# A change to a kernel

A Trainium2 kernel in Tile for eight cores. Each change is traced through the code before it is run; then its result is given, and at the end why.

## The inputs

From the reference program:

~~~python
kernel_name = 'mk_seq_preln_d1_jaxref_r8_e61fa3'
~~~

The reference program's inputs, by name, type and shape, before any split over the cores:

~~~text
L0_attn_chunk: bfloat16 [16, 512, 128]
L0_attn_Wq: bfloat16 [128, 128]
L0_attn_bq: bfloat16 [128]
L0_attn_Wk: bfloat16 [128, 128]
L0_attn_bk: bfloat16 [128]
L0_attn_Wv: bfloat16 [128, 128]
L0_attn_bv: bfloat16 [128]
L0_attn_Wo: bfloat16 [128, 128]
L0_attn_bo: bfloat16 [128]
L0_ffn_gate_w: bfloat16 [8, 128]
L0_ffn_gate_b: bfloat16 [8]
L0_ffn_w1: bfloat16 [8, 256, 128]
L0_ffn_b1: bfloat16 [8, 256]
L0_ffn_w3: bfloat16 [8, 256, 128]
L0_ffn_b3: bfloat16 [8, 256]
L0_ffn_w2: bfloat16 [8, 128, 128]
L0_ffn_b2: bfloat16 [8, 128]
L0_ffn_sw1: bfloat16 [256, 128]
L0_ffn_sb1: bfloat16 [256]
L0_ffn_sw3: bfloat16 [256, 128]
L0_ffn_sb3: bfloat16 [256]
L0_ffn_sw2: bfloat16 [128, 128]
L0_ffn_sb2: bfloat16 [128]
~~~

## The kernel

This version passes the check below.

~~~python
import concourse.bass as bass
from concourse import mybir
from concourse.dve_ops import TENSOR_MUL_SAT
BF = mybir.dt.bfloat16
F32 = mybir.dt.float32
A = mybir.AluOpType
F = mybir.ActivationFunctionType
AX = mybir.AxisListType
ALL = ("core_a", "core_b", "hbm")
ALPHA = 1.702
LIMIT = 7.0
def input_shard_spec():
    s = {"L0_attn_chunk": (ALL, None, None)}
    for n in ("w1", "w3", "w2"):
        s["L0_ffn_" + n] = (ALL, None, None)
    for n in ("b1", "b3"):
        s["L0_ffn_" + n] = (ALL, None)
    return s
def kernel(tc, ins, outs):
    nc = tc.nc
    out = outs[0]
    a = {k[len("L0_attn_"):]: v for k, v in ins.items() if k.startswith("L0_attn_")}
    f = {k[len("L0_ffn_"):]: v for k, v in ins.items() if k.startswith("L0_ffn_")}
    x = a["chunk"]
    NB = 2
    with tc.tile_pool(name="const", bufs=1) as cp, \
         tc.tile_pool(name="moe", bufs=5) as mp, \
         tc.tile_pool(name="psb", bufs=3, space=bass.MemoryType.PSUM) as pb, \
         tc.tile_pool(name="pss", bufs=2, space=bass.MemoryType.PSUM) as pss:
        def col(t):
            return t[:].unsqueeze(1)
        ident = cp.tile([128, 128], BF, name="ident")
        nc.gpsimd.memset(ident[:], 1.0)
        nc.gpsimd.affine_select(out=ident[:], in_=ident[:], compare_op=A.is_equal, fill=0.0, base=0,
                                pattern=[[-1, 128]], channel_multiplier=1)
        ones = cp.tile([2, 512], BF, name="ones")
        nc.vector.memset(ones[:], 1.0)
        neg1 = cp.tile([128, 1], F32, name="neg1")
        nc.vector.memset(neg1[:], -1.0)
        nhalf = cp.tile([128, 4], F32, name="nhalf")
        nc.vector.memset(nhalf[:], -0.5)
        warm = cp.tile([128, 1], F32, name="warm")
        nc.scalar.activation(warm[:], neg1[:], F.Exp)
        brow = cp.tile([2, 2, 128], BF, name="brow")
        nc.vector.memset(brow[:], 1.0)
        xs = [cp.tile([128, 4, 128], BF, name=f"x{b}") for b in range(NB)]
        wa = cp.tile([128, 4, 128], BF, name="wa")
        bvc = cp.tile([128, 1], BF, name="bvc")
        bob = cp.tile([128, 128], BF, name="bob")
        we = cp.tile([128, 2, 5, 128], BF, name="we")
        be = cp.tile([128, 2, 4], BF, name="be")
        gw = cp.tile([8, 128], BF, name="gw")
        gb = cp.tile([128, 8], BF, name="gb")
        b2 = cp.tile([9, 128], BF, name="b2")
        nc.sync.dma_start(out=xs[0][:], in_=x[0].rearrange("(p c) d -> p c d", c=4))
        nc.scalar.dma_start(out=wa[:, 1], in_=a["Wk"][:, :])
        nc.sync.dma_start(out=wa[:, 0], in_=a["Wq"][:, :])
        nc.sync.dma_start(out=brow[0:1, 0], in_=a["bq"][:].unsqueeze(0))
        nc.sync.dma_start(out=brow[0:1, 1], in_=a["bk"][:].unsqueeze(0))
        nc.gpsimd.dma_start(out=wa[:, 3], in_=a["Wo"][:, :])
        nc.gpsimd.dma_start(out=wa[:, 2], in_=a["Wv"][:, :])
        nc.sync.dma_start(out=xs[1][:], in_=x[1].rearrange("(p c) d -> p c d", c=4))
        nc.gpsimd.dma_start(out=bvc[:], in_=col(a["bv"]))
        nc.gpsimd.dma_start(out=bob[:], in_=a["bo"][:].partition_broadcast(128))
        nc.sync.dma_start(out=we[:, 0, 0:2], in_=f["w1"][0].rearrange("(p t) d -> p t d", t=2))
        nc.sync.dma_start(out=we[:, 0, 2:4], in_=f["w3"][0].rearrange("(p t) d -> p t d", t=2))
        nc.sync.dma_start(out=we[:, 0, 4], in_=f["w2"][0])
        nc.sync.dma_start(out=be[:, 0, 0:2], in_=f["b1"][0].rearrange("(p t) -> p t", t=2))
        nc.sync.dma_start(out=be[:, 0, 2:4], in_=f["b3"][0].rearrange("(p t) -> p t", t=2))
        nc.sync.dma_start(out=we[:, 1, 0:2], in_=f["sw1"][:, :].rearrange("(p t) d -> p t d", t=2))
        nc.sync.dma_start(out=we[:, 1, 2:4], in_=f["sw3"][:, :].rearrange("(p t) d -> p t d", t=2))
        nc.sync.dma_start(out=we[:, 1, 4], in_=f["sw2"][:, :])
        nc.sync.dma_start(out=be[:, 1, 0:2], in_=f["sb1"][:].rearrange("(p t) -> p t", t=2))
        nc.sync.dma_start(out=be[:, 1, 2:4], in_=f["sb3"][:].rearrange("(p t) -> p t", t=2))
        nc.sync.dma_start(out=gw[:], in_=f["gate_w"][:, :])
        nc.sync.dma_start(out=gb[:], in_=f["gate_b"][:].partition_broadcast(128))
        nc.sync.dma_start(out=b2[0:8, :], in_=f["b2"][:, :])
        nc.sync.dma_start(out=b2[8:9, :], in_=f["sb2"][:].unsqueeze(0))
        mask = cp.tile([128, 4, 128], BF, name="mask")
        nc.gpsimd.memset(mask[:], 1.0)
        nc.gpsimd.affine_select(out=mask[:], in_=mask[:], compare_op=A.is_ge, fill=0.0, base=0,
                                pattern=[[0, 4], [1, 128]], channel_multiplier=-1)
        asb, vps, xn2 = [], [], []
        for b in range(NB):
            t = cp.tile([128, 4, 512], BF, name=f"asb{b}")
            for j in range(1, 4):
                nc.gpsimd.memset(t[:, j, 0:128 * j], 0.0)
            asb.append(t)
            t = cp.tile([128, 4, 129], BF, name=f"vp{b}")
            nc.gpsimd.memset(t[:, :, 128:129], 1.0)
            vps.append(t)
            t = cp.tile([128, 4, 128], BF, name=f"xn2{b}")
            nc.gpsimd.memset(t[:, :, 127:128], 1.0)
            xn2.append(t)
        cws = []
        for b in range(NB):
            t = cp.tile([128, 4, 9], BF, name=f"cw{b}")
            nc.gpsimd.memset(t[:, :, 8:9], 1.0)
            cws.append(t)
        def transpose_to(dst, srcs, scale=None, eng="act"):
            n = len(srcs)
            pt = pss.tile([128, n, 128], BF, name="pt", tag="s")
            for i, s in enumerate(srcs):
                k = s.shape[0]
                nc.tensor.transpose(pt[:, i, 0:k], s, ident[0:k, 0:k])
            k = srcs[0].shape[0]
            if eng == "act":
                if scale is None:
                    nc.scalar.copy(dst, pt[:, :, 0:k])
                else:
                    nc.scalar.mul(dst, pt[:, :, 0:k], scale)
            else:
                nc.vector.tensor_copy(dst, pt[:, :, 0:k])
        wqkT = cp.tile([128, 2, 128], BF, name="wqkT")
        woT = cp.tile([128, 1, 128], BF, name="woT")
        wvoT = cp.tile([128, 128], BF, name="wvoT")
        bvo = cp.tile([1, 128], BF, name="bvo")
        gwT = cp.tile([128, 1, 8], BF, name="gwT")
        wx = cp.tile([128, 2, 4, 128], BF, name="wx")
        wT = cp.tile([128, 2, 5, 128], BF, name="wT")
        wall = cp.tile([128, 8, 640], BF, name="wall")
        def attn_prep():
            transpose_to(wqkT[:], [wa[:, 0], wa[:, 1]])
            transpose_to(woT[:], [wa[:, 3]])
            pvo = pss.tile([128, 2, 128], F32, name="pvo", tag="s")
            nc.tensor.matmul(pvo[:, 0], wa[:, 2], woT[:, 0], start=True, stop=True, skip_group_check=True)
            nc.tensor.matmul(pvo[0:1, 1], bvc[:], woT[:, 0], start=True, stop=True, skip_group_check=True)
            nc.scalar.copy(wvoT[:], pvo[:, 0])
            nc.scalar.copy(bvo[:], pvo[0:1, 1])
        def expert_prep(i):
            nc.gpsimd.tensor_tensor(wx[:, i, :, 0:127], we[:, i, 0:4, 0:127],
                                    we[:, i, 0:4, 127:128].to_broadcast([128, 4, 127]), A.subtract)
            nc.gpsimd.tensor_copy(wx[:, i, :, 127], be[:, i])
            yield
            transpose_to(wT[:, i, 0:4], [wx[:, i, k] for k in range(4)])
            transpose_to(wT[:, i, 4:5], [we[:, i, 4]], scale=1.0 / ALPHA)
            if i == 0:
                mine = wT[:, 0].rearrange("p k f -> p (k f)")
                with tc.collective(replica_groups=[list(range(8))], shared_outs=[wall[:]], sems=1) as cc:
                    (recv,) = cc.sems
                    inc = cc.remote_dma_broadcast_einops(wall[:], mine, remote_sem=recv, repeat="R p f -> S p R f")
                    cc.wait_inc(recv, inc, acquire=[wall[:]])
            yield
        def gate_prep():
            gwa = cp.tile([8, 1, 128], BF, name="gwa")
            nc.gpsimd.tensor_tensor(gwa[:, 0, 0:127], gw[:, 0:127], gw[:, 127:128].to_broadcast([8, 127]), A.subtract)
            nc.gpsimd.memset(gwa[:, 0, 127:128], 0.0)
            transpose_to(gwT[:], [gwa[:, 0]])
        def wexp(e, k):
            if e == 8:
                return wT[:, 1, k]
            return wall[:, e, 128 * k:128 * k + 128]
        def layernorm(dst, src, tag, width, pool):
            st = cp.tile([128, 4, 6], F32, name="st" + tag)
            mv = cp.tile([128, 4, 2], F32, name="mv" + tag)
            for c in range(4):
                nc.vector.bn_stats(st[:, c], src[:, c])
            for c in range(4):
                nc.vector.bn_aggr(mv[:, c], st[:, c])
            rs = cp.tile([128, 4], F32, name="rs" + tag)
            nc.vector.tensor_scalar(rs[:], mv[:, :, 1], 1e-5, None, A.add)
            nc.gpsimd.tensor_tensor(rs[:], rs[:], nhalf[:], A.pow)
            if pool:
                tmp = cp.tile([128, 4, 128], F32, name="lt" + tag)
                nc.gpsimd.tensor_tensor(tmp[:], src[:], mv[:, :, 0:1].to_broadcast([128, 4, 128]), A.subtract)
                nc.gpsimd.tensor_tensor(dst[:, :, 0:width], tmp[:, :, 0:width],
                                        rs[:].unsqueeze(2).to_broadcast([128, 4, width]), A.mult)
            else:
                for c in range(4):
                    nc.vector.tensor_scalar(dst[:, c, 0:width], src[:, c, 0:width], mv[:, c, 0:1], rs[:, c:c + 1],
                                            A.subtract, A.mult)
        x1s, xT2s, cwbs, cwTs = [None] * 2, [None] * 2, [None] * 2, [None] * 2
        last_exp = []
        def attention(b):
            xn1 = cp.tile([128, 4, 128], BF, name=f"xn1{b}")
            layernorm(xn1, xs[b], f"a{b}", 128, b == 1)
            yield
            xb = cp.tile([128, 4, 128], F32, name=f"xb{b}")
            nc.gpsimd.tensor_tensor(xb[:], xs[b][:], bob[:].unsqueeze(1).to_broadcast([128, 4, 128]), A.add)
            pt = pss.tile([128, 4, 128], BF, name="pt1", tag="s")
            for c in range(4):
                nc.tensor.transpose(pt[:, c], xn1[:, c], ident[:])
            xT = cp.tile([128, 512], BF, name=f"xT{b}")
            nc.scalar.copy(xT[:].rearrange("d (p c) -> d c p", c=4), pt[:])
            yield
            z = pb.tile([128, 2, 512], F32, name="z", tag="b")
            for i in range(2):
                nc.tensor.matmul(z[:, i], brow[:, i], ones[:], start=True, stop=False)
                nc.tensor.matmul(z[:, i], wqkT[:, i], xT[:], start=False, stop=True)
            ez = cp.tile([128, 2, 512], BF, name=f"ez{b}")
            nc.scalar.activation(ez[:], z[:], F.Exp, bias=neg1[:])
            qk = cp.tile([128, 2, 512], BF, name=f"qk{b}")
            nc.vector.scalar_tensor_tensor(qk[:], z[:], 1.0, ez[:], A.max, A.min)
            yield
            pv = pss.tile([128, 4, 128], F32, name="pv", tag="s")
            for j in range(4):
                nc.tensor.matmul(pv[:, j], ones[0:1, 0:128], bvo[:], start=True, stop=False, skip_group_check=True)
                nc.tensor.matmul(pv[:, j], xT[:, 128 * j:128 * j + 128], wvoT[:], start=False, stop=True,
                                 skip_group_check=True)
            nc.scalar.copy(vps[b][:, :, 0:128], pv[:])
            yield
            pd = pss.tile([128, 4, 128], F32, name="pd", tag="s")
            for j in range(4):
                nc.tensor.matmul(pd[:, j], qk[:, 1, 128 * j:128 * j + 128], qk[:, 0, 128 * j:128 * j + 128],
                                 start=True, stop=True, skip_group_check=True)
            po2 = pb.tile([128, 2, 512], F32, name="po2", tag="b")
            offs = [po2[:, 0, 0:384], po2[:, 1, 0:256], po2[:, 1, 256:384]]
            for j in range(3):
                nc.tensor.matmul(offs[j], qk[:, 1, 128 * j:128 * j + 128], qk[:, 0, 128 * j + 128:512],
                                 start=True, stop=True, skip_group_check=True)
            diag = asb[b][:].rearrange("s j t -> s (j t)")
            diag = bass.AP(diag.tensor, diag.offset, [list(diag.ap[0]), [640, 4], [1, 128]])
            nc.vector.tensor_tensor(diag, pd[:], mask[:], A.mult)
            for j in range(3):
                nc.scalar.copy(asb[b][:, j, 128 * j + 128:512], offs[j])
            yield
            po = pb.tile([128, 4, 256], F32, name="po", tag="b")
            av = asb[b][:].rearrange("s j (p c) -> s j c p", c=4)
            for c in range(4):
                for j in range(4):
                    nc.tensor.matmul(po[:, c, 0:129], av[:, j, c], vps[b][:, j], start=(j == 0), stop=(j == 3),
                                     skip_group_check=True)
            rd = cp.tile([128, 4], F32, name=f"rd{b}")
            nc.vector.tensor_scalar(rd[:], po[:, :, 128], 1e-6, None, A.add)
            nc.vector.reciprocal(rd[:], rd[:])
            x1 = cp.tile([128, 4, 128], F32, name=f"x1{b}")
            for c in range(4):
                nc.vector.scalar_tensor_tensor(x1[:, c], po[:, c, 0:128], rd[:, c:c + 1], xb[:, c], A.mult, A.add)
            x1s[b] = x1
            yield
            layernorm(xn2[b], x1, f"b{b}", 127, b == 1)
            pt = pss.tile([128, 4, 128], BF, name="pt2", tag="s")
            for c in range(4):
                nc.tensor.transpose(pt[:, c], xn2[b][:, c], ident[:])
            xT2 = cp.tile([128, 512], BF, name=f"xT2{b}")
            nc.scalar.copy(xT2[:].rearrange("d (c p) -> d c p", c=4), pt[:])
            xT2s[b] = xT2
            yield
            pg = pss.tile([128, 4, 8], F32, name="pg", tag="s")
            for c in range(4):
                nc.tensor.matmul(pg[:, c], xT2[:, 128 * c:128 * c + 128], gwT[:, 0], start=True, stop=True,
                                 skip_group_check=True)
            mx = cp.tile([128, 4], F32, name=f"mx{b}")
            nc.vector.tensor_reduce(mx[:], pg[:], AX.X, A.max)
            sc = cp.tile([128, 4, 8], F32, name=f"sc{b}")
            nc.vector.tensor_tensor(sc[:], pg[:], mx[:].unsqueeze(2).to_broadcast([128, 4, 8]), A.subtract)
            last_exp.append(nc.scalar.activation(sc[:], sc[:], F.Exp))
            sm = cp.tile([128, 4], F32, name=f"sm{b}")
            nc.vector.tensor_reduce(sm[:], sc[:], AX.X, A.add)
            nc.vector.reciprocal(sm[:], sm[:])
            nc.vector.tensor_tensor(sc[:], sc[:], sm[:].unsqueeze(2).to_broadcast([128, 4, 8]), A.mult)
            bi = cp.tile([128, 4, 8], F32, name=f"bi{b}")
            nc.vector.tensor_tensor(bi[:], sc[:], gb[:].unsqueeze(1).to_broadcast([128, 4, 8]), A.add)
            m8 = cp.tile([128, 4, 8], F32, name=f"m8{b}")
            for c in range(4):
                nc.vector.max(m8[:, c], bi[:, c])
            nc.vector.tensor_tensor(bi[:], bi[:], m8[:, :, 1:2].to_broadcast([128, 4, 8]), A.is_ge)
            cw = cws[b]
            nc.vector.tensor_tensor(cw[:, :, 0:8], bi[:], sc[:], A.mult)
            yield
            pc = pss.tile([128, 4, 128], BF, name="pc", tag="s")
            for c in range(4):
                nc.tensor.transpose(pc[0:9, c], cw[:, c], ident[:])
            cwT = cp.tile([9, 512], BF, name=f"cwT{b}")
            nc.scalar.copy(cwT[:].rearrange("e (c p) -> e c p", c=4), pc[0:9])
            cwTs[b] = cwT
            cwd = nc.dram_tensor(f"cwd{b}", [8, 512], BF)
            nc.sync.dma_start(out=cwd[:, :], in_=cwT[0:8, :])
            cwb = cp.tile([128, 8, 512], BF, name=f"cwb{b}")
            nc.sync.dma_start(out=cwb[:].rearrange("p e t -> p (e t)"),
                              in_=cwd[:, :].flatten().partition_broadcast(128))
            cwbs[b] = cwb
            yield
        def step(g, n=1):
            for _ in range(n):
                next(g, None)
        a0, a1 = attention(0), attention(1)
        p0, p1 = expert_prep(0), expert_prep(1)
        step(a0)
        attn_prep()
        step(a0, 2)
        step(a1, 1)
        step(p0, 1)
        step(a0, 2)
        step(p0, 1)
        step(a1, 2)
        step(a0, 1)
        step(p1, 2)
        gate_prep()
        step(a1, 2)
        step(a0, 1)
        step(a1, 1)
        step(a0, 1)
        step(a0, 20)
        step(a1, 20)
        def unit(b, y, q, experts, first):
            n = 512 // len(experts)
            lo = 256 * q
            h1 = pb.tile([128, 2, 512], F32, name="h1", tag="b")
            h3 = pb.tile([128, 2, 512], F32, name="h3", tag="b")
            rhs = xT2s[b][:, lo:lo + n]
            for w0, h in ((0, h1), (2, h3)):
                for k in range(2):
                    for i, e in enumerate(experts):
                        nc.tensor.matmul(h[:, k, n * i:n * i + n], wexp(e, w0 + k), rhs, start=True, stop=True,
                                         skip_group_check=True)
            t1 = mp.tile([128, 2, 512], BF, name="t1")
            nc.scalar.copy(t1[:], h1[:])
            gl = mp.tile([128, 2, 512], BF, name="gl")
            nc.vector.custom_op(TENSOR_MUL_SAT, out=gl[:], in0=h3[:], in1=t1[:], s0=LIMIT, s1=-3.0e38)
            s = mp.tile([128, 512], BF, name="s")
            nc.scalar.activation(s[:], gl[:, 0], F.Silu, scale=ALPHA)
            if experts[0] < 8:
                sd = mp.tile([128, 512], BF, name="sd")
                e0 = experts[0]
                nc.gpsimd.tensor_tensor(sd[:].rearrange("p (e t) -> p e t", t=n), s[:].rearrange("p (e t) -> p e t", t=n),
                                        cwbs[b][:, e0:e0 + len(experts), lo:lo + n], A.mult)
            else:
                sd = s
            nc.vector.tensor_scalar(gl[:, 1], gl[:, 1], -LIMIT, 1.0, A.max, A.add)
            at = mp.tile([128, 512], BF, name="at")
            nc.vector.tensor_tensor(at[:], sd[:], gl[:, 1], A.mult)
            for i, e in enumerate(experts):
                for c in range(n // 128):
                    nc.tensor.matmul(y[:, lo // 128 + c], at[:, n * i + 128 * c:n * i + 128 * c + 128], wexp(e, 4),
                                     start=(first and c == 0), stop=False, skip_group_check=True)
        def finish(b, y, c0, c1):
            for c in range(c0, c1):
                nc.tensor.matmul(y[:, c], cwTs[b][:, 128 * c:128 * c + 128], b2[:], start=False, stop=True,
                                 skip_group_check=True)
            n = 128 * (c1 - c0)
            yo = cp.tile([128, n], BF, name=f"yo{b}{c0}")
            nc.vector.tensor_tensor(yo[:].rearrange("p (c d) -> p c d", d=128), y[:, c0:c1], x1s[b][:, c0:c1], A.add)
            every = cp.tile([128, 8, n], BF, name=f"every{b}{c0}")
            with tc.collective(replica_groups=[list(range(8))], shared_outs=[every[:]], sems=1) as cc:
                (recv,) = cc.sems
                inc = cc.remote_dma_broadcast_einops(every[:], yo[:], remote_sem=recv, repeat="R p f -> S p R f")
                cc.wait_inc(recv, inc, acquire=[every[:]])
            ov = out[:, :, :].rearrange("(r b) (p c) d -> b p r c d", b=2, c=4)
            nc.sync.dma_start(out=ov[b][:, :, c0:c1], in_=every[:].rearrange("p r (c d) -> p r c d", d=128))
        for b in range(NB):
            y = pss.tile([128, 4, 128], F32, name=f"y{b}", tag="s")
            unit(b, y, 0, [8], True)
            for q in range(2):
                for e in range(0, 8, 2):
                    unit(b, y, q, [e, e + 1], False)
                if b == 1:
                    finish(b, y, 2 * q, 2 * q + 2)
            if b == 0:
                finish(b, y, 0, 4)
~~~

## The check

Each version is built for the chip and then run in the instruction-level simulator with its race detector on. The run must end, and the outputs must be finite and agree with the reference within bounds. A version can fail by a data race, a semaphore race, a deadlock, NaN or inf, wrong values, a read of memory that it has not written, or a refusal by the build. The simulator fills memory that was never written with NaN and refuses most reads of bytes that still belong to an earlier tile. Tile gives a tile its slot at its first write; tiles of one tag take their slots in the order in which the code first writes them, while other ready work may be reordered; a deadlock over slots is found when the kernel is built.

## Change 1, to the kernel above

~~~diff
--- before.py
+++ after.py
@@ -25,8 +25,9 @@
     NB = 2
     with tc.tile_pool(name="const", bufs=1) as cp, \
          tc.tile_pool(name="moe", bufs=5) as mp, \
-         tc.tile_pool(name="psb", bufs=3, space=bass.MemoryType.PSUM) as pb, \
-         tc.tile_pool(name="pss", bufs=2, space=bass.MemoryType.PSUM) as pss:
+         tc.tile_pool(name="psb", bufs=2, space=bass.MemoryType.PSUM) as pb, \
+         tc.tile_pool(name="pss", bufs=3, space=bass.MemoryType.PSUM) as pss, \
+         tc.tile_pool(name="psy", bufs=2, space=bass.MemoryType.PSUM) as py:
         def col(t):
             return t[:].unsqueeze(1)
         ident = cp.tile([128, 128], BF, name="ident")
@@ -37,8 +38,9 @@
         nc.vector.memset(ones[:], 1.0)
         neg1 = cp.tile([128, 1], F32, name="neg1")
         nc.vector.memset(neg1[:], -1.0)
-        nhalf = cp.tile([128, 4], F32, name="nhalf")
-        nc.vector.memset(nhalf[:], -0.5)
+        eps = cp.tile([128, 1], F32, name="eps")
+        nc.vector.memset(eps[:], 1e-5)
+        nc.scalar.preload_act_table_set("natural_log_exp_and_others")
         warm = cp.tile([128, 1], F32, name="warm")
         nc.scalar.activation(warm[:], neg1[:], F.Exp)
         brow = cp.tile([2, 2, 128], BF, name="brow")
@@ -114,7 +116,7 @@
         wqkT = cp.tile([128, 2, 128], BF, name="wqkT")
         woT = cp.tile([128, 1, 128], BF, name="woT")
         wvoT = cp.tile([128, 128], BF, name="wvoT")
-        bvo = cp.tile([1, 128], BF, name="bvo")
+        bvo = cp.tile([1, 4, 128], BF, name="bvo")
         gwT = cp.tile([128, 1, 8], BF, name="gwT")
         wx = cp.tile([128, 2, 4, 128], BF, name="wx")
         wT = cp.tile([128, 2, 5, 128], BF, name="wT")
@@ -126,7 +128,7 @@
             nc.tensor.matmul(pvo[:, 0], wa[:, 2], woT[:, 0], start=True, stop=True, skip_group_check=True)
             nc.tensor.matmul(pvo[0:1, 1], bvc[:], woT[:, 0], start=True, stop=True, skip_group_check=True)
             nc.scalar.copy(wvoT[:], pvo[:, 0])
-            nc.scalar.copy(bvo[:], pvo[0:1, 1])
+            nc.scalar.copy(bvo[:], pvo[0:1, 1:2].to_broadcast([1, 4, 128]))
         def expert_prep(i):
             nc.gpsimd.tensor_tensor(wx[:, i, :, 0:127], we[:, i, 0:4, 0:127],
                                     we[:, i, 0:4, 127:128].to_broadcast([128, 4, 127]), A.subtract)
@@ -158,8 +160,8 @@
             for c in range(4):
                 nc.vector.bn_aggr(mv[:, c], st[:, c])
             rs = cp.tile([128, 4], F32, name="rs" + tag)
-            nc.vector.tensor_scalar(rs[:], mv[:, :, 1], 1e-5, None, A.add)
-            nc.gpsimd.tensor_tensor(rs[:], rs[:], nhalf[:], A.pow)
+            nc.scalar.activation(rs[:], mv[:, :, 1], F.Ln, bias=eps[:])
+            nc.scalar.activation(rs[:], rs[:], F.Exp, scale=-0.5)
             if pool:
                 tmp = cp.tile([128, 4, 128], F32, name="lt" + tag)
                 nc.gpsimd.tensor_tensor(tmp[:], src[:], mv[:, :, 0:1].to_broadcast([128, 4, 128]), A.subtract)
@@ -173,7 +175,7 @@
         last_exp = []
         def attention(b):
             xn1 = cp.tile([128, 4, 128], BF, name=f"xn1{b}")
-            layernorm(xn1, xs[b], f"a{b}", 128, b == 1)
+            layernorm(xn1, xs[b], f"a{b}", 128, False)
             yield
             xb = cp.tile([128, 4, 128], F32, name=f"xb{b}")
             nc.gpsimd.tensor_tensor(xb[:], xs[b][:], bob[:].unsqueeze(1).to_broadcast([128, 4, 128]), A.add)
@@ -193,8 +195,8 @@
             nc.vector.scalar_tensor_tensor(qk[:], z[:], 1.0, ez[:], A.max, A.min)
             yield
             pv = pss.tile([128, 4, 128], F32, name="pv", tag="s")
+            nc.tensor.matmul(pv[:], ones[0:1, 0:128], bvo[:], start=True, stop=False, skip_group_check=True)
             for j in range(4):
-                nc.tensor.matmul(pv[:, j], ones[0:1, 0:128], bvo[:], start=True, stop=False, skip_group_check=True)
                 nc.tensor.matmul(pv[:, j], xT[:, 128 * j:128 * j + 128], wvoT[:], start=False, stop=True,
                                  skip_group_check=True)
             nc.scalar.copy(vps[b][:, :, 0:128], pv[:])
@@ -293,58 +295,119 @@
         step(a0, 1)
         step(a0, 20)
         step(a1, 20)
-        def unit(b, y, q, experts, first):
-            n = 512 // len(experts)
-            lo = 256 * q
-            h1 = pb.tile([128, 2, 512], F32, name="h1", tag="b")
-            h3 = pb.tile([128, 2, 512], F32, name="h3", tag="b")
-            rhs = xT2s[b][:, lo:lo + n]
-            for w0, h in ((0, h1), (2, h3)):
+        prev = {}
+        first_silu = []
+        def pin(key, ins):
+            if key in prev:
+                tc.add_manual_dep(ins.ins, prev[key].ins.name,
+                                  mybir.DependencyInfo(mybir.DependencyClass.NoSync, mybir.DependencyReason.DATA))
+            prev[key] = ins
+            return ins
+        ys = {}
+        class Unit:
+            def __init__(self, b, q, experts, first, last):
+                self.b, self.q, self.ex, self.first, self.last = b, q, experts, first, last
+                self.n = 512 // len(experts)
+                self.lo = 256 * q
+            def mm(self):
+                n = self.n
+                rhs = xT2s[self.b][:, self.lo:self.lo + n]
+                self.h1 = [pss.tile([128, 512], F32, name="h1", tag="s") for _ in range(2)]
+                self.h3 = pb.tile([128, 2, 512], F32, name="h3", tag="b")
+                for w0, h in ((0, self.h1), (2, [self.h3[:, 0], self.h3[:, 1]])):
+                    for k in range(2):
+                        for i, e in enumerate(self.ex):
+                            pin("pe", nc.tensor.matmul(h[k][:, n * i:n * i + n], wexp(e, w0 + k), rhs, start=True,
+                                                       stop=True, skip_group_check=True))
+            def t1(self):
+                self.t = mp.tile([128, 2, 512], BF, name="t1")
                 for k in range(2):
-                    for i, e in enumerate(experts):
-                        nc.tensor.matmul(h[:, k, n * i:n * i + n], wexp(e, w0 + k), rhs, start=True, stop=True,
-                                         skip_group_check=True)
-            t1 = mp.tile([128, 2, 512], BF, name="t1")
-            nc.scalar.copy(t1[:], h1[:])
-            gl = mp.tile([128, 2, 512], BF, name="gl")
-            nc.vector.custom_op(TENSOR_MUL_SAT, out=gl[:], in0=h3[:], in1=t1[:], s0=LIMIT, s1=-3.0e38)
-            s = mp.tile([128, 512], BF, name="s")
-            nc.scalar.activation(s[:], gl[:, 0], F.Silu, scale=ALPHA)
-            if experts[0] < 8:
-                sd = mp.tile([128, 512], BF, name="sd")
-                e0 = experts[0]
-                nc.gpsimd.tensor_tensor(sd[:].rearrange("p (e t) -> p e t", t=n), s[:].rearrange("p (e t) -> p e t", t=n),
-                                        cwbs[b][:, e0:e0 + len(experts), lo:lo + n], A.mult)
+                    pin("act", nc.scalar.copy(self.t[:, k], self.h1[k][:]))
+            def mul(self):
+                self.gl = mp.tile([128, 2, 512], BF, name="gl")
+                pin("dve", nc.vector.custom_op(TENSOR_MUL_SAT, out=self.gl[:], in0=self.h3[:], in1=self.t[:], s0=LIMIT,
+                                               s1=-3.0e38))
+                pin("dve", nc.vector.tensor_scalar(self.gl[:, 1], self.gl[:, 1], -LIMIT, 1.0, A.max, A.add))
+            def silu(self):
+                self.s = mp.tile([128, 512], BF, name="s")
+                si = pin("act", nc.scalar.activation(self.s[:], self.gl[:, 0], F.Silu, scale=ALPHA))
+                if not first_silu:
+                    first_silu.append(si)
+                    tc.add_manual_dep(si.ins, last_exp[-1].ins.name,
+                                      mybir.DependencyInfo(mybir.DependencyClass.NoSync, mybir.DependencyReason.DATA))
+            def weigh(self):
+                if self.ex[0] == 8:
+                    self.sd = self.s
+                    return
+                n, e0 = self.n, self.ex[0]
+                self.sd = mp.tile([128, 512], BF, name="sd")
+                pin("pool", nc.gpsimd.tensor_tensor(
+                    self.sd[:].rearrange("p (e t) -> p e t", t=n), self.s[:].rearrange("p (e t) -> p e t", t=n),
+                    cwbs[self.b][:, e0:e0 + len(self.ex), self.lo:self.lo + n], A.mult))
+            def at(self):
+                self.a = mp.tile([128, 512], BF, name="at")
+                pin("dve", nc.vector.tensor_tensor(self.a[:], self.sd[:], self.gl[:, 1], A.mult))
+            def out(self):
+                n, b = self.n, self.b
+                for c0 in range(0, n, 256):
+                    q = (self.lo + c0) // 256
+                    if self.first:
+                        ys[b, q] = py.tile([128, 2, 128], F32, name="y", tag="y")
+                    y = ys[b, q]
+                    for i, e in enumerate(self.ex):
+                        for c in range(2):
+                            t0 = n * i + c0 + 128 * c
+                            pin("pe", nc.tensor.matmul(y[:, c], self.a[:, t0:t0 + 128], wexp(e, 4),
+                                                       start=(self.first and c == 0), stop=self.last,
+                                                       skip_group_check=True))
+                    if self.first:
+                        for c in range(2):
+                            t0 = 256 * q + 128 * c
+                            pin("pe", nc.tensor.matmul(y[:, c], cwTs[b][:, t0:t0 + 128], b2[:], start=False,
+                                                       stop=False, skip_group_check=True))
+        yos = {}
+        def finish(b, q):
+            if b not in yos:
+                yos[b] = cp.tile([128, 2, 256], BF, name=f"yo{b}")
+            yo = yos[b]
+            y = ys[b, q]
+            pin("dve", nc.vector.tensor_tensor(yo[:, q].rearrange("p (c d) -> p c d", d=128), y[:],
+                                               x1s[b][:, 2 * q:2 * q + 2], A.add))
+            if b == 0:
+                if q == 1:
+                    send(yo[:].rearrange("p q f -> p (q f)"), 0, 0, 4)
             else:
-                sd = s
-            nc.vector.tensor_scalar(gl[:, 1], gl[:, 1], -LIMIT, 1.0, A.max, A.add)
-            at = mp.tile([128, 512], BF, name="at")
-            nc.vector.tensor_tensor(at[:], sd[:], gl[:, 1], A.mult)
-            for i, e in enumerate(experts):
-                for c in range(n // 128):
-                    nc.tensor.matmul(y[:, lo // 128 + c], at[:, n * i + 128 * c:n * i + 128 * c + 128], wexp(e, 4),
-                                     start=(first and c == 0), stop=False, skip_group_check=True)
-        def finish(b, y, c0, c1):
-            for c in range(c0, c1):
-                nc.tensor.matmul(y[:, c], cwTs[b][:, 128 * c:128 * c + 128], b2[:], start=False, stop=True,
-                                 skip_group_check=True)
+                send(yo[:, q], b, 2 * q, 2 * q + 2)
+        def send(src, b, c0, c1):
             n = 128 * (c1 - c0)
-            yo = cp.tile([128, n], BF, name=f"yo{b}{c0}")
-            nc.vector.tensor_tensor(yo[:].rearrange("p (c d) -> p c d", d=128), y[:, c0:c1], x1s[b][:, c0:c1], A.add)
             every = cp.tile([128, 8, n], BF, name=f"every{b}{c0}")
             with tc.collective(replica_groups=[list(range(8))], shared_outs=[every[:]], sems=1) as cc:
                 (recv,) = cc.sems
-                inc = cc.remote_dma_broadcast_einops(every[:], yo[:], remote_sem=recv, repeat="R p f -> S p R f")
+                inc = cc.remote_dma_broadcast_einops(every[:], src, remote_sem=recv, repeat="R p f -> S p R f")
                 cc.wait_inc(recv, inc, acquire=[every[:]])
             ov = out[:, :, :].rearrange("(r b) (p c) d -> b p r c d", b=2, c=4)
             nc.sync.dma_start(out=ov[b][:, :, c0:c1], in_=every[:].rearrange("p r (c d) -> p r c d", d=128))
+        units = []
         for b in range(NB):
-            y = pss.tile([128, 4, 128], F32, name=f"y{b}", tag="s")
-            unit(b, y, 0, [8], True)
+            units.append(Unit(b, 0, [8], True, False))
             for q in range(2):
-                for e in range(0, 8, 2):
-                    unit(b, y, q, [e, e + 1], False)
-                if b == 1:
-                    finish(b, y, 2 * q, 2 * q + 2)
-            if b == 0:
-                finish(b, y, 0, 4)
+                units += [Unit(b, q, [e, e + 1], False, e == 6) for e in range(0, 8, 2)]
+        N = len(units)
+        LAG = 2
+        units[0].mm()
+        for i in range(N + LAG):
+            if i < N:
+                units[i].t1()
+            if 1 <= i <= N:
+                units[i - 1].silu()
+                units[i - 1].weigh()
+            if i + 1 < N:
+                units[i + 1].mm()
+            if i < N:
+                units[i].mul()
+            if i >= LAG:
+                u = units[i - LAG]
+                u.at()
+                u.out()
+                if u.last:
+                    finish(u.b, u.q)
~~~

### Trace

1. The diff, hunk by hunk.
 - Pools: `psb` goes from `bufs=3` to 2, `pss` from 2 to 3, and a new PSUM pool `psy` has `bufs=2`.
 - Constants: `nhalf` goes, `eps` [128,1] F32 comes, and `preload_act_table_set` is called.
 - `bvo` becomes [1,4,128], filled by a broadcast copy from `pvo`.
 - Layernorm: the add and the Pool `pow` become Ln then Exp on ScalarE.
 - Attention: the first layernorm passes `pool` as False for both b.
 - `pv`: four bias matmuls become one of 512 columns.
 - Expert phase: a `Unit` class with `pin` edges; `h1` becomes two [128,512] tiles of tag "s"; `y` becomes [128,2,128] tiles of tag "y"; `finish` splits off `send`; a software pipeline has `LAG = 2`.

2. Layernorm. `nc.scalar.activation(rs[:], mv[:, :, 1], F.Ln, bias=eps[:])` gives ln(var+1e-5), and Exp with scale -0.5 gives its inverse square root. `eps` is written by `nc.vector.memset(eps[:], 1e-5)` before any use. Are there readers of `nhalf` left? Its only reader was the removed `pow` line. The in-place `rs` pair is a tracked dependency. The named set holds both exp and ln. The arithmetic matches the old form.

3. `bvo`. The copy reads `pvo[0:1, 1:2]`, shape [1,1,128], broadcast to [1,4,128], and writes all 512 elements. The source repeats, which is harmless for a read. ScalarE may read PSUM. Each block of `bvo` holds the same 128 values.

4. `pv`. The single matmul has K=1, M=128, N=512: 512 fp32, exactly one bank. With `start=True` it clears the bank's bits, then writes and sets every column. The four following matmuls have `start=False` and add. In the old form each later j's start cleared bits of regions already complete. The sums are equal, so no fault arises here.

5. Expert loop, first trips. `units[0].mm()` takes two "s" slots and one `h3`. At i=0: `t1` reads both `h1` tiles, `units[1].mm()` takes the third "s" slot and one slot freed by `t1(0)`, then `mul(0)` reads `h3(0)`. At i=1: `t1(1)`, `silu(0)`, `mm(2)`, `mul(1)`; `h3(2)` needs the slot released by `mul(0)`, which stands earlier in DVE order. At i=2: `at(0)`, `out(0)`. Can the pins form a cycle? PE order is mm0, mm1, mm2, mm3, out0; each mm(i+1) waits on t1(i) and mul(i-1), neither of which waits on that mm. No cycle is seen.

6. `mp` with five slots per tag: `gl(i)` lives until `at(i)` two trips later, so at most three are live. `t1` lives within its trip. That closes the slot question for `mp`.

7. `y` lifetimes. N = 2 × 9 = 18. Unit 0 has one expert, n=512, so `range(0, 512, 256)` opens `ys[0,0]` and `ys[0,1]`. Unit 4 (e=6, q=0) closes the first, unit 8 the second. Unit 9 opens both of b=1 in trip 11, while `finish(0,1)` is issued in trip 10. So two `y` tiles are live together, which the two slots allow. Unit 17 at trip 19, the last trip, closes `ys[1,1]`.

8. Accumulation inside a `y`. `start=(self.first and c == 0)` clears the bank once; c=1 overwrites with clear bits; the `cwTs`/`b2` matmuls and later units add. This is right provided each `y` has its own bank. Suppose the two shared one bank: the start on q=1 would clear the bits of q=0, and the next matmul into q=0 would overwrite its partial sum. The kernel thus needs two separate banks for "y".

9. PSUM total. Tile pads a PSUM tile to one bank, and the Trainium skill's PSUM page gives 8 banks of 2 KiB per partition.
 - Tag "b": `z` [128,2,512] F32 is 2 × 512 × 4 = 4096 bytes, two banks; `po` [128,4,256] F32 is also 4096; `po2` and `h3` too. Two slots: 4 banks.
 - Tag "s": largest tile `pv`, `pd` or `h1`, 512 × 4 = 2048 bytes, one bank. Three slots: 3 banks.
 - Tag "y": [128,2,128] F32 is 2 × 128 × 4 = 1024 bytes, padded to one bank. Two slots: 2 banks.
 Sum 4 + 3 + 2 = 9 banks, 18432 bytes against 16384.

10. Check of that sum against the passing version: tag "b" 3 × 2 = 6, tag "s" 2 × 1 = 2, 8 in all, exactly full. Can the pools overlap in time? All are opened in one `with` statement that spans the kernel, so all three stand at once. Without padding, 8192 + 6144 + 2048 = 16384 would just fit, but then both `y` tiles share a bank and step 8 follows, with finite wrong sums. Either reading ends badly; the padding rule decides for the first.

11. Remaining places. `send(yo[:, q], ...)` passes [128,256] for b=1 and `yo` flattened to [128,512] for b=0; `every` is sized 8 × n, matching both. The name `out` in `send` is the kernel's output, as a method name is not in that scope. The definition of `preload_act_table_set` is not printed and is left open. The NoSync edge from the first Silu to `last_exp[-1]` points to an earlier instruction on the same engine.

12. Weighing. The excess of one PSUM bank is certain on every schedule and is met at build time. Behind it stands only the shared-bank reading, with wrong values, should the tiles be packed. The forecast is that the build finds no space in PSUM.

Verdict before the run: the build refuses it (chance of passing: 5 in 100).

### Result

The version was refused by the build.

~~~text
ValueError: Not enough space for pool "psy" with 4 kb per partition, max_allocated=0 in MemoryType.PSUM. There was 1 banks left
Pool allocated at kernel.py:36
~~~

## Trying a fix

Step 9 of the trace found this fault. Pool "psy" asks for 4 kb, two padded banks, while "psb" and "pss" hold 4 + 3, leaving the message's 1 bank. One bank must go; "psy" needs both and `h3` needs its overlap, while tag "s" works with two.

~~~diff
--- before.py
+++ after.py
@@ -27,5 +27,5 @@
          tc.tile_pool(name="moe", bufs=5) as mp, \
          tc.tile_pool(name="psb", bufs=2, space=bass.MemoryType.PSUM) as pb, \
-         tc.tile_pool(name="pss", bufs=3, space=bass.MemoryType.PSUM) as pss, \
+         tc.tile_pool(name="pss", bufs=2, space=bass.MemoryType.PSUM) as pss, \
          tc.tile_pool(name="psy", bufs=2, space=bass.MemoryType.PSUM) as py:
         def col(t):
~~~

The pools now take 4 + 2 + 2 = 8 banks, exactly full. The new risk is a slot deadlock on tag "s": both slots hold the `h1` pair of one unit. `units[i + 1].mm()` stands after `units[i].t1()`, whose two copies free them, and attention passed with two. Left open are the table preload and the `add_manual_dep` calls, which the refusal kept the build from reaching. Chance of passing: 85 in 100.

The patched version passed the check.

The run confirms that eight banks suffice and that two "s" slots bring no deadlock; the patched version was not run on a chip. The patch cures the fault, adding no more order than the missing slot imposes, and gives up the third "s" slot. Merging both `y` halves into one bank, in a pool of one slot, could keep it, but only if the second half's `start` is dropped, since it would clear the first half's bits as step 8 says. The forecast's "kept the build from reaching" is unsupported: the message names only where the pool was allocated.

## Why change 1 failed

The rules that decide are 8 banks of 2 KiB per partition (the Trainium skill's PSUM page), a tile padded to a whole bank, and pools opened in one `with` standing together (the code). Before the change `psb` and `pss` took 3 × 2 + 2 × 1 = 8 banks, and each `y` was a tile of tag "s" inside that total, so it needed no pool of its own.

On a chip. The build refuses this version, so no program exists and nothing reaches a chip.

The trace in hindsight. The verdict before the run was right, by the right cause; step 9 decided it. The trip numbers of step 7 also hold: `finish(0, 1)` in trip 10, unit 9's `out` in trip 11, unit 17's in trip 19.

The result settles the doubt of step 10: slots are padded to banks, since two unpadded 1024-byte tiles would have fitted the one bank left. The shared-bank fault of steps 8 and 10 therefore did not arise, and the patched version keeps each `y` in its own bank. There `units[1].mm()` of step 5 takes both "s" slots from the copies in `t1(0)`, which stand before it. Step 11 left `preload_act_table_set` open; the patched version keeps that call and passed.

To carry over. When a change adds a PSUM pool or alters `bufs`, sum slots times whole banks over all tags of all pools open together, rounding the largest tile of each tag up to whole banks of 2 KiB. When a slot is then taken away, check that the reads which free the remaining slots stand before the next tile's first write.
